# A change to a kernel

A Trainium2 kernel in raw Bass. Each change is traced through the code before it is run; then its result is given, and at the end why.

## The inputs

From the reference program:

~~~python
kernel_name = 'mk_seq_preln_d2_jaxref_r4_1a75cc'
~~~

The reference program's inputs, by name, type and shape:

~~~text
L0_attn_x: float32 [2, 1024, 1024]
L0_attn_wq: float32 [1024, 1024]
L0_attn_wk: float32 [1024, 256]
L0_attn_wv: float32 [1024, 256]
L0_attn_wo: float32 [1024, 1024]
L0_ffn_W_res: float32 [16, 1024]
L0_ffn_W_pre: float32 [4, 1024]
L0_ffn_W_post: float32 [4, 1024]
L0_ffn_H_res_base: float32 [4, 4]
L0_ffn_H_pre_base: float32 [4]
L0_ffn_H_post_base: float32 [4]
L0_ffn_gate: float32 [1]
L0_ffn_W_branch: float32 [256, 256]
L1_attn_Wq: float32 [1024, 1024]
L1_attn_Wk: float32 [1024, 256]
L1_attn_Wv: float32 [1024, 256]
L1_attn_Wo: float32 [1024, 1024]
L1_ffn_W_base: float32 [1024, 1024]
L1_ffn_b_base: float32 [1024]
L1_ffn_W_gate: float32 [8, 1024]
L1_ffn_W_thr: float32 [1024]
L1_ffn_b_thr: float32 [1]
L1_ffn_A_w: float32 [8, 16, 1024]
L1_ffn_B_w: float32 [8, 1024, 16]
~~~

## The kernel

This version passes the check below. Parts that the changes do not touch are left out, as marked.

~~~python
from contextlib import ExitStack, contextmanager
import numpy as np
import concourse.bass as bass
from concourse import mybir
F32 = mybir.dt.float32
F32R = mybir.dt.float32r
BF16 = mybir.dt.bfloat16
ALU = mybir.AluOpType
ACT = mybir.ActivationFunctionType
AX = mybir.AxisListType
P = 128
B, S, D = 2, 1024, 1024
T = B * S
NT = T // P
ST_ = S // P
KC = D // P
HD = 32
NG = 8
GH = 4
BANK = 512
NQC = S // BANK
NX_BUF = 6
NX_AHEAD = 4
LN_EPS = 1e-5
RMS_EPS = 1.1920929e-07
THETA = 10000.0
MASKED = -1e30
N_WCHUNK = 12
ds = bass.ds
UNITS = [(qc, ki) for qc in range(NQC) for ki in range(4 * qc + 4)]
NU = len(UNITS)
DIAGONAL = [e for e, (qc, ki) in enumerate(UNITS) if ki >= 4 * qc]
CHUNK_END = [e for e, (qc, ki) in enumerate(UNITS) if ki == 4 * qc + 3]
def unit_offset(e):
    qc, ki = UNITS[e]
    return max(0, ki * P - qc * BANK)
def score_uses():
    out = []
    for qt in range(ST_):
        for kc in range(qt // 4 + 1):
            n = min(BANK, (qt + 1) * P - kc * BANK)
            m = BANK // n if BANK % n == 0 else 1
            for h in range(0, GH, m):
                out.append((qt, kc, n, tuple(range(h, h + m)), kc == qt // 4))
    return out
USES = score_uses()
SECOND_HALF = [qt for qt, *_ in USES].index(ST_ // 2)
PIECES = 8
def columns(step):
    what, e, _ = step
    n = BANK - unit_offset(e)
    return 2 * max(n, BANK // 2) if what == "ST" else 4 * n
def iteration(full_s=True, proj=True, ahead=False):
    steps = [[("ST", e + 1, 0), ("ST", e + 1, 1), ("PV", e, 0), ("PV", e, 1)] for e in range(NU)]
    steps[-1] = steps[-1][2:]
    after = {step: [] for unit in steps for step in unit}
# ... lines 57 to 95 left out
def prologue():
# ... lines 97 to 104 left out
    for step in order:
        out.append(step)
        if step[0] == "P" and (4, 0) <= step[1:3] <= (5, 0):
            n += 1
            while k * S_STEPS < n * len(USES) and k < len(USES):
                out.append(("S", k))
                k += 1
            if n == S_STEPS:
                out.append(("MT", 0))
    assert k == len(USES)
    return out[PIECES:]
S_STEPS = 3 * PIECES - 5
VALUES = (3, 4)
LO_ORDER = (0, 1, 2, 5)
def bank_plan(order, spare=()):
    last, plan, n, held = {}, {}, 0, None
    for step in order:
        what = step[0]
        if what == "P" and step[-1] == 0:
            held = spare[len([k for k in plan if k[0] == "P"]) % len(spare)] if spare else \
                min((0, 1), key=lambda x: last.get(x, -1))
            plan[step[:-1]] = [None, held, last.get(held, -1)]
        if what == "P" and step[-1] == PIECES - 1:
            plan[step[:-1]][0] = n
            last[held], held = n, None
            n += 1
        if what in ("S", "MT", "VT"):
            bank = min((x for x in (0, 1) if x != held), key=lambda x: last.get(x, -1))
            plan[step] = [n, bank, last.get(bank, -1)]
            last[bank] = n
            n += 1
    return plan, n
def attention(nc, sem, layer, x_in, wqkv, cos_in, sin_in, swap, oT_d):
    kT_d = nc.dram_tensor(f"kT_{layer}", (2, B, NG * HD, S), F32, kind="Internal").ap()
    q_d = nc.dram_tensor(f"q_{layer}", (2, 2, P, S), F32, kind="Internal").ap()
    m_d = nc.dram_tensor(f"rowmax_{layer}", (2, GH * ST_, P), F32, kind="Internal").ap()
    scale = 1.0 / float(np.sqrt(np.float32(HD)))
    s = {n: sem(f"a{layer}_{n}") for n in (
        "const", "table", *(f"xf{i}" for i in range(NX_BUF)), *(f"xl{i}" for i in range(NX_AHEAD)), "stats", "pow", "z_ready", "zT_ready", "zT_hi", "zT_evac",
        "wl0", "wl1", "w_hi", "w_ready", "sh_ready", "sh_free", "roped", "q_hi", "q_lo", "v_ready",
        "k_out", "q_out", "qs00", "qs01", "qs10", "qs11", "ks0", "ks1", "mx_ready", "mT_ready", "m_out", "mr0", "mr1", "st_ready",
        "exp_done", "mask_done", "pv_done", "acc_copied", "norm_done", "vg_ready", "os0", "os1",
        "pool_turn", "sp_turn", "pe_turn")}
    x_first, x_loaded = [s[f"xf{i}"] for i in range(NX_BUF)], [s[f"xl{i}"] for i in range(NX_AHEAD)]
    w_loaded = (s["wl0"], s["wl1"])
    max_row, o_stored = (s["mr0"], s["mr1"]), (s["os0"], s["os1"])
    stacked, k_stacked = [[s[f"qs{i}{c}"] for c in range(2)] for i in range(2)], (s["ks0"], s["ks1"])
    QS, KS = 3 * 16, 3 * 16
    ZT0, W0, SH0, R0, E0, PV0, AC0, N0, ST0, DMA0 = 4, 2, 1, 4, 2, 2, 2, 1, 2, 16
    pro, body, body6, body7 = prologue(), iteration(), iteration(proj=False), iteration(False, False)
    ahead7 = iteration(False, False, True)
    plan_pro, U_PRO = bank_plan(pro, spare=(2, 3, 4, 5))
    plan = {id(order): bank_plan(order)[0] for order in (body, body6, body7, ahead7)}
    U_IT, U_IT6 = bank_plan(body)[1], bank_plan(body6)[1]
    U_BATCH = U_PRO + 6 * U_IT + U_IT6 + 1
    RB = 20
    with ExitStack() as ctx:
        def sb(name, shape, dt=F32):
            return ctx.enter_context(nc.sbuf_tensor(f"a{layer}_{name}", shape, dt))
        ident = sb("ident", [P, P])
        identb = sb("identb", [P, P], BF16)
        negmask = sb("negmask", [P, P], BF16)
        ones = sb("ones", [P, HD])
        nhalf = sb("nhalf", [P, 1])
        cos = sb("cos", [P, S])
        sin = sb("sin", [P, S])
        xin = [sb(f"xin{i}", [P, D]) for i in range(2)]
        stat = [sb(f"stat{i}", [P, 2, 6]) for i in range(2)]
        mv = [sb(f"mv{i}", [P, 4]) for i in range(2)]
        xT = [sb(f"xT_{n}", [P, KC, S], F32R) for n in ("hi", "lo")]
        wraw = [sb(f"wraw{i}", [P, KC, P]) for i in range(2)]
        w = [[sb(f"w_{n}{i}", [P, KC, P], F32R) for n in ("hi", "lo")] for i in range(2)]
        rot = [sb(f"rot{i}", [P, BANK]) for i in range(2)]
        swp = [sb(f"swp{i}", [P, BANK]) for i in range(2)]
        stg = [sb(f"stg_{n}", [P, S], F32R) for n in ("hi", "lo")]
        qst = [sb(f"qst{i}", [P, GH, S], F32R) for i in range(2)]
        kst = [sb(f"kst{i}", [P, S], F32R) for i in range(2)]
        vT = sb("vT", [P, S])
        vall = sb("vall", [P, ST_, NG * HD])
        vg = [sb(f"vg{i}", [P, ST_, HD]) for i in range(2)]
# ... lines 185 to 190 left out
        pst = ctx.enter_context(nc.psum_tensor(f"a{layer}_pst", [P, 2, 2, BANK], F32))
        psh = ctx.enter_context(nc.psum_tensor(f"a{layer}_psh", [P, 2, BANK], F32))
        ppv = ctx.enter_context(nc.psum_tensor(f"a{layer}_ppv", [P, BANK], F32))
        pden = ctx.enter_context(nc.psum_tensor(f"a{layer}_pden", [P, BANK], F32))
        xbuf = [x[:, :] for x in xin] + [p[:, 2 * i:2 * i + 2, :].rearrange("p h n -> p (h n)")
                                         for p in prob for i in range(2)]
        x_next = [x[:, :] for x in xin] + [vT[:, :], wraw[0][:, :, :].rearrange("p k n -> p (k n)")]
        mx_hq = [mx[:, i, :].rearrange("p (h q) -> p h q", q=ST_) for i in range(2)]
        block = ctx.enter_context(nc.Block())
        def bank(i):
            return psh[:, i, :] if i < 2 else pst[:, (i - 2) // 2, i % 2, :]
        def pst_banks(k, half):
            return pst[:, k % 2, half, :]
        def psh_banks(k, half):
            return psh[:, half, :]
        def batches(eng, batch):
            with eng.Fori(0, B - 1) as b:
                batch(b, False)
            batch(B - 1, True)
        def over_groups(b, eng, group, last):
            u0 = 1 + b * U_BATCH + U_PRO
            with eng.Fori(0, NG // 2 - 1) as j:
                for par in range(2):
                    group(body, b, j * 2 + par, j, par, u0 + (j * 2 + par) * U_IT)
            group(body6, b, NG - 2, NG // 2 - 1, 0, u0 + 6 * U_IT)
            group(body7 if last else ahead7, b, NG - 1, NG // 2 - 1, 1, u0 + 6 * U_IT + U_IT6)
        @block.sync
        def _(sp):
            def load_w(n, chunk, par):
                sp.wait_ge(s["w_ready"], n + 1)
                sp.dma_start(wraw[par][:, :, :], wqkv[chunk]).then_inc(w_loaded[par], 16)
            def store_k(b, p):
                sp.wait_ge(s["q_lo"], b * RB + 2 * p + 2)
                for part in range(2):
                    sp.dma_start(kT_d[part, ds(b, 1), p * P:(p + 1) * P, :].rearrange("o p n -> p (o n)"),
                                 stg[part][:, :].bitcast(F32)).then_inc(s["k_out"], 16)
            def stack_queries(u, par, c):
                cols = slice(c * BANK, (c + 1) * BANK)
                for part in range(2):
                    sp.dma_start(q_d[par, part, :, cols], stg[part][:, cols].bitcast(F32)).then_inc(s["q_out"], 16)
                sp.wait_ge(s["q_out"], (u + 1) * 32)
                for row, part in enumerate((0, 1, 0)):
                    sp.dma_start(qst[par][row * HD:(row + 1) * HD, :, cols].bitcast(F32),
                                 q_d[par, part, :, cols].rearrange("(h p) n -> p h n", p=HD))\
                        .then_inc(stacked[par][c], 16)
            def stack_keys(b, g, par):
                for row, part in enumerate((0, 0, 1)):
                    src = kT_d[part, ds(b, 1), ds(g * HD, HD), :].rearrange("o p n -> p (o n)")
                    sp.dma_start(kst[par][row * HD:(row + 1) * HD, :].bitcast(F32), src).then_inc(k_stacked[par], 16)
            def row_max(b, g, par):
                n = b * NG + g
                sp.wait_ge(s["mT_ready"], n + 1)
                sp.dma_start(m_d[par], mT[:, :]).then_inc(s["m_out"], 16)
                sp.wait_ge(s["m_out"], DMA0 + n * 16 + 16)
                sp.dma_start(qst[par][96:97, :, :].rearrange("o h n -> o (h n)").bitcast(F32),
                             m_d[par].rearrange("a (o n) -> o (a n)", o=1)).then_inc(max_row[par], 16)
            def store_o(b, g, qc):
                sp.wait_ge(s["norm_done"], N0 + (b * NG + g) * 2 + qc + 1)
                sp.dma_start(oT_d[ds(g, 1), :, ds(b * ST_ + qc * 4, 4), :].rearrange("o p t n -> p (o t) n"),
                             oT[qc][:, :].rearrange("p (t n) -> p t n", n=P)).then_inc(o_stored[qc], 16)
# ... lines 251 to 261 left out
                        sp.sem_inc(s["sp_turn"], 1)
# ... lines 263 to 273 left out
                            sp.sem_inc(s["sp_turn"], 1)
                        if k >= NX_AHEAD:
                            sp.wait_ge(s["zT_ready"], ZT0 + ((b + 1) * ST_ + k - NX_AHEAD) * 2 + 2)
                            sp.sem_inc(s["sp_turn"], 1)
# ... lines 278 to 290 left out
            def batch(b, last):
                sp.wait_ge(s["zT_ready"], ZT0 + (b + 1) * 2 * ST_)
                sp.sem_inc(s["sp_turn"], 1)
                for p in range(2, 8):
                    load_w(b * N_WCHUNK + p, p, p % 2)
                    if p in (2, 3):
                        store_k(b, p - 2)
                    if p in (4, 7):
                        g = p // 7
                        sp.wait_ge(s["k_out"], b * 64 + 64)
                        sp.sem_inc(s["sp_turn"], 1)
                        sp.wait_ge(s["st_ready"], ST0 + b * NG * 2 * NU)
                        sp.sem_inc(s["sp_turn"], 1)
                        if g == 1:
                            row_max(b, 0, 0)
# ... lines 306 to 316 left out
        def _(pool):
            def reciprocal_deviation(tile, k):
                pool.wait_ge(s["stats"], tile + 1)
                pool.tensor_tensor(mv[k % 2][:, 3:4], mv[k % 2][:, 2:3], nhalf[:, :], ALU.pow).then_inc(s["pow"], 1)
            def copy_v(b, g, par):
                pool.sem_inc(s["pool_turn"], 1)
                pool.tensor_copy(vg[par][:, :, :], vall[:, :, ds(g * HD, HD)]).then_inc(s["vg_ready"], 1)
            def group(order, b, g, gh, par, u):
                n = b * NG + g
                for what, e, *half in order:
                    if what == "ST" and half == [1] and e in DIAGONAL:
                        off = unit_offset(e)
                        pool.wait_ge(s["exp_done"], E0 + (n * NU + e) * 2 + 2)
                        pool.sem_inc(s["pool_turn"], 1)
                        blk = prob[e % 2][:, :, off:off + P]
                        pool.affine_select(out=blk, in_=blk, compare_op=ALU.is_ge, fill=0.0, base=0,
                                           pattern=[[0, GH], [1, P]], channel_multiplier=-1)\
                            .then_inc(s["mask_done"], 1)
                    if what == "XS":
                        reciprocal_deviation((b + 1) * ST_ + e, e)
                if order is body:
                    pool.wait_ge(s["pv_done"], PV0 + n * NU + NU)
                    copy_v(b, g + 2, par)
            pool.memset(ident[:, :], 0.0)
            pool.memset(negmask[:, :], 0.0)
            pool.memset(ones[:, :], 1.0)
            pool.memset(nhalf[:, :], -0.5)
            pool.drain()
            for i in range(2):
                pool.memset(kst[i][96:97, :].bitcast(F32), -1.0)
            pool.drain()
            pool.affine_select(out=ident[:, :], in_=ident[:, :], compare_op=ALU.not_equal, fill=1.0, base=0,
                               pattern=[[-1, P]], channel_multiplier=1)
            pool.affine_select(out=negmask[:, :], in_=negmask[:, :], compare_op=ALU.is_ge, fill=MASKED, base=0,
                               pattern=[[-1, P]], channel_multiplier=1)
            pool.drain()
            pool.tensor_copy(identb[:, :], ident[:, :])
            pool.drain().then_inc(s["const"], 1)
            for k in range(ST_):
                reciprocal_deviation(k, k)
            def batch(b, last):
                pool.wait_ge(s["v_ready"], b * 4 + 4)
                copy_v(b, 0, 0)
                copy_v(b, 1, 1)
                over_groups(b, pool, group, last)
            batches(pool, batch)
        @block.scalar
        def _(act):
            def w_hi(n, half_n, par):
                act.wait_ge(w_loaded[par], half_n * 16 + 16)
                act.wait_ge(s["roped"], 2 * n + 2)
                act.activation(w[par][0][:, :, :], wraw[par][:, :, :], ACT.Copy).then_inc(s["w_hi"], 1)
            def xT_hi(tile, k, banks):
                for half in range(2):
                    act.wait_ge(s["zT_ready"], ZT0 + tile * 2 + half + 1)
                    act.activation(xT[0][:, 4 * half:4 * half + 4, k * P:(k + 1) * P],
                                   banks(k, half).rearrange("p (k n) -> p k n", n=P), ACT.Copy).then_inc(s["zT_hi"], 1)
            def part_hi(n, c):
                act.wait_ge(s["roped"], R0 + 2 * n + c + 1)
                act.activation(stg[0][:, c * BANK:(c + 1) * BANK], rot[c][:, :], ACT.Copy).then_inc(s["q_hi"], 1)
            def group(order, b, g, gh, par, u):
                n = b * NG + g
                for what, k, *part in order:
                    if what == "ST":
                        off = unit_offset(k)
                        half = part[0]
                        if half == 0:
                            act.wait_ge(s["pv_done"], n * NU + k + 1)
                        act.wait_ge(s["st_ready"], ST0 + (n * NU + k) * 2 + half + 1)
                        act.activation(prob[k % 2][:, 2 * half:2 * half + 2, off:], pst[:, half, :, off:],
                                       ACT.Exp, scale=scale).then_inc(s["exp_done"], 1)
                    if what == "PV" and part == [1] and k in CHUNK_END:
                        q = n * 2 + CHUNK_END.index(k)
                        act.wait_ge(s["pv_done"], PV0 + n * NU + k + 1)
# ... lines 391 to 409 left out
            def batch(b, last):
                for p in range(6):
# ... lines 412 to 416 left out
                    if p == 5:
                        act.wait_ge(stacked[0][0], (b * 4 + 1) * QS)
                    if p not in VALUES:
                        for c in range(2 if p < 5 else 1):
                            part_hi(b * N_WCHUNK + p, c)
                over_groups(b, act, group, last)
            batches(act, batch)
        @block.vector
        def _(dve):
            def w_lo(n, par):
                dve.wait_ge(s["w_hi"], n + 1)
                dve.tensor_tensor(w[par][1][:, :, :], wraw[par][:, :, :], w[par][0][:, :, :].bitcast(F32),
                                  ALU.subtract).then_inc(s["w_ready"], 1)
            def statistics(buf, k):
                for i in range(2):
                    dve.bn_stats(stat[k % 2][:, i, :], buf[:, i * BANK:(i + 1) * BANK])
                dve.drain()
                dve.bn_aggr(mv[k % 2][:, 0:2], stat[k % 2][:, :, :])
                dve.drain()
                dve.tensor_scalar(mv[k % 2][:, 2:3], mv[k % 2][:, 1:2], LN_EPS, None, ALU.add)\
                    .then_inc(s["stats"], 1)
            def normalise(tile, buf, k):
                dve.wait_ge(s["pow"], tile + 1)
                dve.tensor_scalar(buf, buf, mv[k % 2][:, 0:1], mv[k % 2][:, 3:4], ALU.subtract, ALU.mult)\
                    .then_inc(s["z_ready"], 1)
            def xT_lo(tile, k, banks):
                for half in range(2):
                    dve.wait_ge(s["zT_hi"], tile * 2 + half + 1)
                    at = (slice(None), slice(4 * half, 4 * half + 4), slice(k * P, (k + 1) * P))
                    dve.tensor_tensor(xT[1][at], banks(k, half).rearrange("p (k n) -> p k n", n=P),
                                      xT[0][at].bitcast(F32), ALU.subtract).then_inc(s["zT_evac"], 1)
            def rotate(u, at, c):
                dve.drain()
                dve.wait_ge(s["sh_ready"], u + 1)
                dve.tensor_tensor(rot[c][:, :], bank(at), cos[:, c * BANK:(c + 1) * BANK], ALU.mult)
                dve.stream_shuffle(swp[c][:, :], bank(at), swap).then_inc(s["sh_free"], 1)
                dve.drain()
                dve.tensor_tensor(swp[c][:, :], swp[c][:, :], sin[:, c * BANK:(c + 1) * BANK], ALU.mult)
                dve.drain()
                dve.tensor_tensor(rot[c][:, :], rot[c][:, :], swp[c][:, :], ALU.add).then_inc(s["roped"], 1)
            def part_lo(r, c):
                cols = slice(c * BANK, (c + 1) * BANK)
                dve.wait_ge(s["q_hi"], r + 1)
                dve.tensor_tensor(stg[1][:, cols], rot[c][:, :], stg[0][:, cols].bitcast(F32), ALU.subtract)\
                    .then_inc(s["q_lo"], 1)
            def maximum(u, at, k):
                qt, kc, n, heads, _ = USES[k]
                m = len(heads)
                dve.wait_ge(s["sh_ready"], u + 1)
                dve.tensor_reduce(mx_hq[kc][:, heads[0]:heads[0] + m, qt],
                                  psh[:, at, 0:m * n].rearrange("p (m n) -> p m n", n=n), AX.X, ALU.max)\
                    .then_inc(s["sh_free"], 1)
            def max_rows(u, at):
                dve.tensor_tensor(mx_hq[0][:, :, 4:], mx_hq[0][:, :, 4:], mx_hq[1][:, :, 4:], ALU.max)\
                    .then_inc(s["mx_ready"], 1)
                dve.wait_ge(s["sh_ready"], u + 1)
                dve.tensor_copy(mT[:, :], psh[0:GH * ST_, at, 0:P]).then_inc(s["sh_free"], 1)
                dve.drain().then_inc(s["mT_ready"], 1)
            def group(order, b, g, gh, par, u):
                n = b * NG + g
                for step in order:
                    what, k = step[:2]
                    if what == "P" and step[-1] == PIECES - 1:
                        i, at, _ = plan[id(order)][step[:-1]]
                        rotate(u + i, at, 0 if k == "next" else k)
                    if what == "S":
                        i, at, _ = plan[id(order)][step]
                        maximum(u + i, at, k)
                    if what == "MT":
                        i, at, _ = plan[id(order)][step]
# ... lines 487 to 510 left out
            dve.drain().then_inc(s["w_ready"], W0)
            dve.drain().then_inc(s["sh_free"], SH0)
            dve.drain().then_inc(s["roped"], R0)
            dve.drain().then_inc(s["norm_done"], N0)
# ... lines 515 to 526 left out
            def batch(b, last):
                w_lo(b * N_WCHUNK + 1, 1)
                for step in pro:
                    what, p = step[:2]
                    if what == "P":
# ... lines 532 to 538 left out
                        if p in VALUES:
                            dve.wait_ge(s["sh_ready"], u + 1)
                            dve.tensor_copy(vT[:, c * BANK:(c + 1) * BANK], bank(at)).then_inc(s["sh_free"], 1)
                            dve.drain().then_inc(s["roped"], 1)
                        else:
                            rotate(u, at, c)
                        if c == 1 and p not in VALUES:
                            for h in range(2 if p < 5 else 1):
                                part_lo(b * RB + 2 * LO_ORDER.index(p) + h, h)
                    if what == "VT":
# ... lines 549 to 551 left out
                        dve.tensor_copy(vall[:, 4 * c:4 * c + 4, (p - VALUES[0]) * P:(p - VALUES[0] + 1) * P],
                                        bank(at).rearrange("p (k n) -> p k n", n=P)).then_inc(s["sh_free"], 1)
                        dve.drain().then_inc(s["v_ready"], 1)
                    if what == "S":
# ... lines 556 to 565 left out
        def _(pe):
            def project(n, u, where, par, c, piece):
                _, at, prev = where
                if piece == 0:
                    pe.wait_ge(s["w_ready"], W0 + n + 1)
                    pe.wait_ge(s["sh_free"], SH0 + u + prev + 1)
                passes = [(k, a, x) for k in range(KC) for a, x in ((0, 0), (0, 1), (1, 0))]
                step = len(passes) // PIECES
                for i in range(piece * step, (piece + 1) * step):
                    k, a, x = passes[i]
                    mm = pe.matmul(bank(at), w[par][a][:, k, :], xT[x][:, k, c * BANK:(c + 1) * BANK],
                                   start=(i == 0), stop=(i == len(passes) - 1))
                if piece == PIECES - 1:
                    mm.then_inc(s["sh_ready"], 1)
            def x_transposes(tile, k, buf, banks, n_banks):
                pe.wait_ge(s["z_ready"], tile + 1)
                for half in range(2):
                    pe.wait_ge(s["zT_evac"], ZT0 + tile * 2 + half + 1 - n_banks)
                    for i in range(4):
                        tr = pe.transpose(banks(k, half)[:, i * P:(i + 1) * P],
                                          buf[:, (4 * half + i) * P:(4 * half + i + 1) * P], ident[:, :])
                    tr.then_inc(s["zT_ready"], 1)
            def row_scores(u, where, par, k):
                _, at, prev = where
                qt, kc, n, heads, last = USES[k]
                pe.wait_ge(s["sh_free"], SH0 + u + prev + 1)
                for i, h in enumerate(heads):
                    mm = pe.matmul(psh[:, at, i * n:(i + 1) * n], qst[par][0:96, h, qt * P:(qt + 1) * P],
                                   kst[par][0:96, kc * BANK:kc * BANK + n], start=True, stop=not last,
                                   skip_group_check=True)
                    if last:
                        mm = pe.matmul(psh[:, at, (i + 1) * n - P:(i + 1) * n], identb[:, :], negmask[:, :],
                                       start=False, stop=True, skip_group_check=True)
                mm.then_inc(s["sh_ready"], 1)
            def transpose_max(n, u, where):
                _, at, prev = where
                pe.wait_ge(s["mx_ready"], n + 1)
                pe.wait_ge(s["sh_free"], SH0 + u + prev + 1)
                pe.transpose(psh[0:GH * ST_, at, 0:P], mx[:, 0, :], ident[:, :]).then_inc(s["sh_ready"], 1)
            def group(order, b, g, gh, par, u):
                n = b * NG + g
                for step in order:
                    what, k = step[:2]
                    if what == "XT":
                        if k == 0:
                            pe.wait_ge(s["sh_free"], SH0 + u)
                            pe.sem_inc(s["pe_turn"], 1)
                        x_transposes((b + 1) * ST_ + k, k, x_next[k % NX_AHEAD], psh_banks, 2)
                    if what == "P" and k == "next":
                        if step[-1] == 0:
                            pe.wait_ge(s["zT_evac"], ZT0 + (b + 2) * 2 * ST_)
                            pe.sem_inc(s["pe_turn"], 1)
                        project((b + 1) * N_WCHUNK, u, plan[id(order)][step[:-1]], 0, 0, step[-1])
                    elif what == "P":
# ... lines 620 to 628 left out
                    if what == "ST":
# ... lines 630 to 635 left out
                        for hh in range(2):
                            mm = pe.matmul(pst[:, half, hh, off:], kst[par][0:97, ki * P:(ki + 1) * P],
                                           qst[par][0:97, 2 * half + hh, qc * BANK + off:(qc + 1) * BANK],
                                           start=True, stop=True)
                        mm.then_inc(s["st_ready"], 1)
                    if what == "PV":
                        qc, ki = UNITS[k]
                        off = unit_offset(k)
                        part = step[2]
                        if part == 0:
                            if k == 0:
                                pe.wait_ge(s["vg_ready"], n + 1)
# ... lines 648 to 670 left out
            def batch(b, last):
                pe.wait_ge(s["exp_done"], E0 + b * NG * NU * 2)
                pe.sem_inc(s["pe_turn"], 1)
                pe.wait_ge(s["zT_evac"], ZT0 + (b + 1) * 2 * ST_)
                pe.sem_inc(s["pe_turn"], 1)
                for step in pro:
# ... lines 677 to 680 left out
                    if what == "VT":
                        _, at, prev = plan_pro[step]
                        c = step[2]
                        if c == 0:
                            pe.wait_ge(s["roped"], R0 + (b * N_WCHUNK + p) * 2 + 2)
                        pe.wait_ge(s["sh_free"], SH0 + u + prev + 1)
                        for k in range(4):
                            tr = pe.transpose(psh[:, at, k * P:(k + 1) * P],
# ... lines 689 to 696 left out
                    if what == "MT":
                        transpose_max(b * NG, u, plan_pro[step])
                pe.wait_ge(s["sh_free"], SH0 + 1 + b * U_BATCH + U_PRO)
                pe.sem_inc(s["pe_turn"], 1)
                over_groups(b, pe, group, last)
            batches(pe, batch)
def output_projection(nc, sem, layer, oT_d, wo, x_in, x_out):
# ... lines 704 to 708 left out
    TURNS = NT // 4
    with ExitStack() as ctx:
        def sb(name, shape, dt=F32):
            return ctx.enter_context(nc.sbuf_tensor(f"o{layer}_{name}", shape, dt))
# ... lines 713 to 717 left out
        pout = ctx.enter_context(nc.psum_tensor(f"o{layer}_pout", [P, 2, 2, BANK], F32))
# ... lines 719 to 721 left out
            def load_w(k):
                sp.dma_start(wraw[k][:, :], wo[k * P:(k + 1) * P, :]).then_inc(w_loaded[k], 16)
            def load_o(i, par):
                sp.wait_ge(s["o_lo"], i + 1)
                sp.dma_start(oraw[par][:, :, :].rearrange("p g (t n) -> p g t n", n=P),
                             oT_d[:, :, ds(i * 2, 2), :].rearrange("g p t n -> p g t n")).then_inc(o_loaded[par], 16)
# ... lines 728 to 734 left out
            def turn(j, more):
                for q in range(4):
                    sp.wait_ge(stored[q % 2], DMA0 + (j * 2 + q // 2) * 16)
                    sp.dma_start(xres[q % 2][:, :], x_in[ds((j * 4 + q) * P, P), :]).then_inc(x_loaded[q % 2], 16)
                    if q % 2 == 1:
                        sp.wait_ge(s["sum"], S0 + (j * 4 + q) * 2)
                        sp.dma_start(x_out[ds((j * 4 + q - 1) * P, P), :], xres[0][:, :]).then_inc(stored[0], 16)
                        if more:
                            load_o(j * 2 + 2 + q // 2, q // 2)
                        sp.wait_ge(s["sum"], S0 + (j * 4 + q) * 2 + 2)
                        sp.dma_start(x_out[ds((j * 4 + q) * P, P), :], xres[1][:, :]).then_inc(stored[1], 16)
# ... lines 746 to 752 left out
            def o_hi(i, i_half, par):
                act.wait_ge(o_loaded[par], i_half * 16 + 16)
                act.wait_ge(s["mm"], M0 - 4 + i * 4)
                act.activation(o[par][0][:, :, :], oraw[par][:, :, :], ACT.Copy).then_inc(s["o_hi"], 1)
# ... lines 757 to 766 left out
        def _(dve):
            def o_lo(i, par):
                dve.wait_ge(s["o_hi"], i + 1)
                dve.tensor_tensor(o[par][1][:, :, :], oraw[par][:, :, :], o[par][0][:, :, :].bitcast(F32),
                                  ALU.subtract).then_inc(s["o_lo"], 1)
# ... lines 772 to 779 left out
            def turn(j, more):
                for q in range(4):
                    if q == 0:
                        o_lo(j * 2 + 1, 1)
                    if q == 2 and more:
                        o_lo(j * 2 + 2, 0)
                    dve.wait_ge(x_loaded[q % 2], (j * 2 + q // 2) * 16 + 16)
                    for half in range(2):
                        cols = slice(half * BANK, (half + 1) * BANK)
                        dve.wait_ge(s["mm"], M0 + (j * 4 + q) * 2 + half + 1)
                        dve.tensor_tensor(xres[q % 2][:, cols], xres[q % 2][:, cols], pout[:, q % 2, half, :],
                                          ALU.add).then_inc(s["sum"], 1)
            with dve.Fori(0, TURNS - 1) as j:
                turn(j, True)
            turn(TURNS - 1, False)
        @block.tensor
        def _(pe):
            pe.sem_inc(s["mm"], M0)
            def turn(j, first=False):
                for q in range(4):
                    par = q // 2
# ... lines 801 to 821 left out
NS = 4
C = D // NS
NL = NS * NS + 2 * NS
SINKHORN_ITERS = 50
TAU = 0.1
def mixing_layer(nc, sem, oT_d, wo, x_in, w24, base24, gate, w_branch, x_out):
# ... lines 828 to 834 left out
    HALF = NS // 2
    with ExitStack() as ctx:
        def sb(name, shape, dt=F32):
            return ctx.enter_context(nc.sbuf_tensor(f"h_{name}", shape, dt))
        ident = sb("ident", [P, P])
# ... lines 840 to 852 left out
        base = sb("base", [P, NL])
# ... lines 854 to 866 left out
        pout = ctx.enter_context(nc.psum_tensor("h_pout", [P, 2, BANK], F32))
        pz = ctx.enter_context(nc.psum_tensor("h_pz", [P, 2, BANK], F32))
        plg = ctx.enter_context(nc.psum_tensor("h_plg", [P, 2, BANK], F32))
        ppre = ctx.enter_context(nc.psum_tensor("h_ppre", [P, BANK], F32))
        py = ctx.enter_context(nc.psum_tensor("h_py", [P, BANK], F32))
        block = ctx.enter_context(nc.Block())
        def lines(buf, axis):
            return buf[:, :, :].rearrange("p t (i j) -> p t i j" if axis == "row" else "p t (i j) -> p t j i", j=NS)
        def spread(v, n=NS):
            return v.unsqueeze(3).broadcast_to([P, NT, v.shape[2], n])
        def tile(buf, t):
            return buf[:, ds(t, 1), :].rearrange("p o n -> p (o n)")
        def turns(eng, turn):
            turn(0, 0, 0, True, False)
            turn(1, 0, 1, True, False)
            with eng.Fori(1, NT // 2 - 1) as j:
                for par in range(2):
                    turn(j * 2 + par, j, par, False, False)
            for par in range(2):
                turn(NT - 2 + par, NT // 2 - 1, par, False, par == 1)
        @block.sync
        def _(sp):
            def load_w(k):
                sp.dma_start(wraw[k], wo[k * P:(k + 1) * P, :]).then_inc(w_loaded[k], 16)
            def load_o(t, j, par):
                sp.wait_ge(s["o_lo"], t + 1)
                sp.dma_start(oraw[:, par, :, :],
                             oT_d[:, :, ds(t, 1), :].rearrange("g p o n -> p g (o n)")).then_inc(o_loaded[par], 16)
            def load_x(t, j, par):
                sp.wait_ge(x_loaded[par], DMA0 + j * 16)
                sp.dma_start(tile(x, t), x_in[ds(t * P, P), :]).then_inc(x_loaded[par], 16)
# ... lines 898 to 919 left out
        def _(pool):
# ... lines 921 to 923 left out
            pool.affine_select(out=ident[:, :], in_=ident[:, :], compare_op=ALU.not_equal, fill=1.0, base=0,
                               pattern=[[-1, P]], channel_multiplier=1).then_inc(s["const"], 1)
            with pool.Fori(0, NT // 2) as j:
                for par in range(2):
# ... lines 928 to 934 left out
            def o_hi(t, j, par):
                act.wait_ge(o_loaded[par], j * 16 + 16)
                act.wait_ge(s["mm"], 2 * t + 2)
                act.activation(o[:, par, 0, :, :], oraw[:, par, :, :], ACT.Copy).then_inc(s["o_hi"], 1)
            def copy_zT(t, par):
                for half in range(2):
                    act.wait_ge(s["logit"], t + 1)
                    act.wait_ge(s["zT_ready"], ZR0 + t * 2 + half + 1)
                    act.activation(zT[par][:, 4 * half:4 * half + 4, :],
                                   pz[:, half, :].rearrange("p (k n) -> p k n", n=P), ACT.Copy).then_inc(s["zT"], 1)
            def copy_logits(t, par):
                act.wait_ge(s["logit"], LG0 + t + 1)
                act.activation(tile(lg, t), plg[:, par, 0:NL], ACT.Copy).then_inc(s["read"], 1)
# ... lines 948 to 956 left out
            def turn(t, j, par, first, last):
                if not last:
                    o_hi(t + 1, j + par, 1 - par)
                if not first or par == 1:
                    copy_zT(t - 1, 1 - par)
                if not first:
                    copy_logits(t - 2, par)
# ... lines 964 to 1005 left out
        def _(dve):
            def o_lo(t, par):
                dve.wait_ge(s["o_hi"], t + 1)
                dve.tensor_tensor(o[:, par, 1, :, :], oraw[:, par, :, :], o[:, par, 0, :, :].bitcast(F32),
                                  ALU.subtract).then_inc(s["o_lo"], 1)
# ... lines 1011 to 1019 left out
            def turn(t, j, par, first, last):
# ... lines 1021 to 1023 left out
                for half in range(2):
                    cols = x[:, ds(t, 1), half * BANK:(half + 1) * BANK].rearrange("p o n -> p (o n)")
                    dve.wait_ge(s["mm"], M0 + 2 * t + half + 1)
                    dve.tensor_tensor(cols, cols, pout[:, half, :], ALU.add).then_inc(s["sum"], 1)
                dve.drain()
                for half in range(2):
# ... lines 1030 to 1033 left out
                dve.drain()
                dve.tensor_scalar(mvt[par][:, 2:3], mvt[par][:, 1:2], LN_EPS, None, ALU.add).then_inc(s["stats"], 1)
                dve.wait_ge(s["rstd"], t + 1)
                dve.tensor_copy(tile(mv, t), mvt[par][:, :])
# ... lines 1038 to 1048 left out
            dve.drain()
            dve.tensor_scalar(rms_e[:, :], rms_e[:, :], RMS_EPS, None, ALU.add).then_inc(s["rms_in"], 1)
            dve.wait_ge(s["rms"], 1)
            dve.wait_ge(s["small"], 64)
# ... lines 1053 to 1064 left out
            dve.tensor_reduce(r64[:, :, :], lines(m, "row"), AX.X, ALU.max)
            dve.drain()
            dve.tensor_tensor(lines(m, "row"), lines(m, "row"), spread(r64[:, :, :]), ALU.subtract)\
                .then_inc(s["e_in"], 1)
            dve.wait_ge(s["e_out"], 2)
            dve.tensor_reduce(r64[:, :, :], lines(e, "row"), AX.X, ALU.add)\
# ... lines 1071 to 1078 left out
            dve.tensor_tensor(lines(m, "row"), lines(m, "row"), spread(r64[:, :, :]), ALU.subtract)
# ... lines 1080 to 1090 left out
            def normalise(axis):
                dve.drain()
                dve.tensor_reduce(r64[:, :, :], lines(m, axis), AX.X, ALU.add)
                dve.drain()
                dve.reciprocal(r64[:, :, :], r64[:, :, :])
                dve.drain()
                dve.tensor_tensor(lines(m, axis), lines(m, axis), spread(r64[:, :, :]), ALU.mult)
# ... lines 1098 to 1107 left out
            def stream(t, n):
                return x[:, ds(t, 1), n * C:(n + 1) * C].rearrange("p o n -> p (o n)")
# ... lines 1110 to 1128 left out
            def project(t, par):
                pe.wait_ge(s["o_lo"], L0 + t + 1)
                for half in range(2):
                    pe.wait_ge(s["sum"], 2 * t + half + 1)
                    passes = [(k, a, b) for k in range(KC) for a, b in ((0, 0), (0, 1), (1, 0))]
                    for i, (k, a, b) in enumerate(passes):
                        mm = pe.matmul(pout[:, half, :], o[:, par, a, k, :], w[:, b, k, half * BANK:(half + 1) * BANK],
                                       start=(i == 0), stop=(i == len(passes) - 1))
                    mm.then_inc(s["mm"], 1)
            def transposes(t, par):
                pe.wait_ge(s["z"], t + 1)
                for half in range(2):
                    pe.wait_ge(s["zT"], 2 * t + half + 1)
                    for k in range(4):
                        tr = pe.transpose(pz[:, half, k * P:(k + 1) * P],
                                          z[par][:, (4 * half + k) * P:(4 * half + k + 1) * P], ident[:, :])
                    tr.then_inc(s["zT_ready"], 1)
            def logits(t, par):
                pe.wait_ge(s["read"], t + 1)
                pe.wait_ge(s["zT"], ZT0 + 2 * t + 2)
                for k in range(KC):
                    mm = pe.matmul(plg[:, par, 0:NL], zT[par][:, k, :], w24_sb[:, k, :],
                                   start=(k == 0), stop=(k == KC - 1))
                mm.then_inc(s["logit"], 1)
            pe.wait_ge(s["const"], 1)
            pe.sem_inc(s["mm"], M0)
# ... lines 1155 to 1170 left out
            def turn(t, j, par, first, last):
                if not (first and par == 0):
                    project(t, par)
                if not first or par == 1:
                    transposes(t - 1, 1 - par)
                if not first:
                    logits(t - 2, par)
# ... lines 1178 to 1209 left out
NE, NR = 8, 16
ER = NE * NR
NX = 256
SCALING = 32.0 / 16.0
MAX_THRESHOLD = 0.125
N_RAW = 2 + KC + 1
def expert_ffn(nc, sem, x_in, w_base, w_small, w_b, bias, b_thr, x_out):
# ... lines 1217 to 1223 left out
    TURNS = NT // 4
    with ExitStack() as ctx:
        def sb(name, shape, dt=F32):
            return ctx.enter_context(nc.sbuf_tensor(f"e_{name}", shape, dt))
        ident = sb("ident", [P, P])
# ... lines 1229 to 1246 left out
        pz = ctx.enter_context(nc.psum_tensor("e_pz", [P, 2, BANK], F32))
        pex = ctx.enter_context(nc.psum_tensor("e_pex", [P, 2, BANK], F32))
        pout = ctx.enter_context(nc.psum_tensor("e_pout", [P, 2, 2, BANK], F32))
        block = ctx.enter_context(nc.Block())
        W = [(w_small[k * P:(k + 4) * P, :].rearrange("(k p) n -> p k n", p=P), 4,
# ... lines 1252 to 1256 left out
        def turns(eng, turn):
            with eng.Fori(0, TURNS - 1) as j:
                turn(j, False)
            turn(TURNS - 1, True)
        @block.sync
        def _(sp):
            def load_x(t, q, j):
                sp.wait_ge(stored[q], DMA0 + j * 16)
                sp.dma_start(x[q][:, :], x_in[ds(t * P, P), :]).then_inc(x_loaded[q], 16)
            def load_w(i):
                src, n, _ = W[i]
                sp.dma_start(wraw[i][:, :].rearrange("p (k n) -> p k n", k=n), src).then_inc(w_loaded[i], 16)
# ... lines 1269 to 1278 left out
            def turn(j, last):
                for q in range(4):
                    sp.wait_ge(s["done"], DN0 + (j * 4 + q) * 2 + 2)
                    sp.dma_start(x_out[ds((j * 4 + q) * P, P), :], x[q][:, :]).then_inc(stored[q], 16)
                    if not last:
                        load_x((j + 1) * 4 + q, q, j + 1)
# ... lines 1285 to 1288 left out
        def _(pool):
# ... lines 1290 to 1292 left out
            pool.affine_select(out=ident[:, :], in_=ident[:, :], compare_op=ALU.not_equal, fill=1.0, base=0,
                               pattern=[[-1, P]], channel_multiplier=1).then_inc(s["const"], 1)
            pool.wait_ge(s["small"], 32)
            def rstd(t, par):
                pool.wait_ge(s["stats"], t + 1)
                pool.tensor_tensor(mv[par][:, 3:4], mv[par][:, 2:3], nhalf[:, :], ALU.pow).then_inc(s["pow"], 1)
            def add_bias(t, q):
                pool.wait_ge(s["z"], t + 1)
                pool.tensor_tensor(x[q][:, :], x[q][:, :], bias_sb[:, :], ALU.add).then_inc(s["xb"], 1)
            rstd(0, 0)
            add_bias(0, 0)
            rstd(1, 1)
            def turn(j, last):
                for q in range(4):
                    if last and q == 3:
                        continue
                    add_bias(j * 4 + q + 1, (q + 1) % 4)
                    if not (last and q == 2):
                        rstd(j * 4 + q + 2, q % 2)
# ... lines 1312 to 1314 left out
            def part_hi(t, par):
                for half in range(2):
                    act.wait_ge(s["zT_ready"], ZR0 + 2 * t + half + 1)
                    act.activation(zT[par][0][:, 4 * half:4 * half + 4, :],
                                   pz[:, half, :].rearrange("p (k n) -> p k n", n=P), ACT.Copy).then_inc(s["zT_hi"], 1)
# ... lines 1320 to 1324 left out
            def experts(t, par):
                act.wait_ge(s["g_in"], t + 1)
                act.activation(ge[:, :], lg[:, :], ACT.Exp).then_inc(s["g_exp"], 1)
                act.wait_ge(s["hwT_ready"], t + 1)
                act.activation(hwT[0][:, :], pex[:, par, NX:NX + P], ACT.Copy).then_inc(s["hw_hi"], 1)
            def turn(j, last):
                for q in range(4):
                    if not (last and q == 3):
                        part_hi(j * 4 + q + 1, (q + 1) % 2)
                    experts(j * 4 + q, q % 2)
            turns(act, turn)
        @block.vector
        def _(dve):
# ... lines 1338 to 1340 left out
            def statistics(t, par, q, jq):
                dve.wait_ge(x_loaded[q], jq * 16 + 16)
                for half in range(2):
                    dve.bn_stats(stat[:, half, :], x[q][:, half * BANK:(half + 1) * BANK])
                dve.drain()
                dve.bn_aggr(mv[par][:, 0:2], stat[:, :, :])
                dve.drain()
                dve.tensor_scalar(mv[par][:, 2:3], mv[par][:, 1:2], LN_EPS, None, ALU.add).then_inc(s["stats"], 1)
            def normalise(t, par, q):
                dve.wait_ge(s["pow"], t + 1)
                dve.wait_ge(s["zT_ready"], 2 * t + 2 + 2)
                dve.tensor_scalar(z[:, :], x[q][:, :], mv[par][:, 0:1], mv[par][:, 3:4],
                                  ALU.subtract, ALU.mult).then_inc(s["z"], 1)
            def part_lo(t, par):
                for half in range(2):
                    dve.wait_ge(s["zT_hi"], 2 * t + half + 1)
                    cols = slice(4 * half, 4 * half + 4)
                    dve.tensor_tensor(zT[par][1][:, cols, :], pz[:, half, :].rearrange("p (k n) -> p k n", n=P),
                                      zT[par][0][:, cols, :].bitcast(F32), ALU.subtract).then_inc(s["zT_lo"], 1)
# ... lines 1360 to 1391 left out
            def expert_lo(t, par):
                dve.wait_ge(s["hw_hi"], t + 1)
                dve.tensor_tensor(hwT[1][:, :], pex[:, par, NX:NX + P], hwT[0][:, :].bitcast(F32), ALU.subtract)\
                    .then_inc(s["hw_lo"], 1)
            def finish(t, par, q):
                dve.wait_ge(s["xb"], t + 1)
                for half in range(2):
                    cols = slice(half * BANK, (half + 1) * BANK)
                    dve.wait_ge(s["out"], 2 * t + half + 1)
                    dve.tensor_tensor(x[q][:, cols], x[q][:, cols], pout[:, par, half, :], ALU.add)\
                        .then_inc(s["done"], 1)
# ... lines 1403 to 1427 left out
        def _(pe):
            THREE = ((0, 0), (0, 1), (1, 0))
            def transposes(t):
                pe.wait_ge(s["z"], t + 1)
                for half in range(2):
                    pe.wait_ge(s["zT_lo"], 2 * t + half + 1)
                    for k in range(4):
                        tr = pe.transpose(pz[:, half, k * P:(k + 1) * P],
                                          z[:, (4 * half + k) * P:(4 * half + k + 1) * P], ident[:, :])
                    tr.then_inc(s["zT_ready"], 1)
            def products(t, par, last=False, first=False):
                pe.wait_ge(s["zT_lo"], ZT0 + 2 * t + 2)
                pe.wait_ge(s["hw_lo"], t + 1)
# ... lines 1441 to 1451 left out
                for half in range(2):
                    pe.wait_ge(s["done"], 2 * t + half + 1)
                    n = 0
                    for k in range(KC):
# ... lines 1456 to 1461 left out
                        if half == 1 and k == KC - 3:
                            pe.wait_ge(s["hw"], t + 1)
                            pe.transpose(pex[:, par, NX:NX + P], hw[:, :], ident[:, :]).then_inc(s["hwT_ready"], 1)
                if first:
                    pe.wait_ge(s["w_lo"], N_RAW)
# ... lines 1467 to 1474 left out
            transposes(0)
            def turn(j, last, first=False):
                for q in range(4):
                    products(j * 4 + q, q % 2, last and q == 3, first and q == 0)
# ... lines 1479 to 1483 left out
def stage(nc):
    taken = []
    def sem(name):
        taken.append(nc.alloc_semaphore(name))
        return taken[-1]
    yield sem
    nc.clear_and_free_semaphores(taken)
    nc.all_engine_barrier()
def build(nc, x, wqkv, rope, wo, ffn0, ffn1, out):
    def scratch(name, shape):
        return nc.dram_tensor(name, shape, F32, kind="Internal").ap()
# ... lines 1495 to 1507 left out
def rope_tables(pair_of, sign_of):
    freq = (1.0 / np.float32(THETA) ** (np.arange(0, HD, 2, dtype=np.float32) / np.float32(HD))).astype(np.float32)
    ang = np.outer(freq[pair_of], np.arange(S, dtype=np.float32)).astype(np.float32)
    cos, sin = np.cos(ang).astype(np.float32), (np.sin(ang) * sign_of[:, None]).astype(np.float32)
    return np.tile(cos, (GH, 1)), np.tile(sin, (GH, 1))
def qkv_layout(wk, wv, wq):
    w = np.concatenate([wk, wq[:, :P], wv, wq[:, P:]], axis=1).reshape(KC, P, N_WCHUNK, P).transpose(2, 1, 0, 3)
    return np.concatenate([w, w[:2]], axis=0)
# ... lines 1516 to 1540 left out
def program(nc, t, out):
    build(nc, t["x"], (t["wqkv0"], t["wqkv1"]), ((t["cos0"], t["sin0"]), (t["cos1"], t["sin1"])),
          (t["wo0"], t["wo1"]), (t["w24"], t["base24"], t["gate"], t["w_branch"]),
          (t["w_base"], t["w_small"], t["w_b"], t["bias"], t["b_thr"]), out)
def kernel(**inputs):
    import concourse.bacc as bacc
    from concourse.bass_utils import run_bass_kernel_spmd
    nc = bacc.Bacc("TRN2", target_bir_lowering=False, num_devices=1)
    arrays = laid_out({n: np.asarray(v) for n, v in inputs.items()})
    aps = {n: nc.dram_tensor(f"in_{n}", v.shape, F32, kind="ExternalInput").ap() for n, v in arrays.items()}
    out = nc.dram_tensor("out", (T, D), F32, kind="ExternalOutput").ap()
    program(nc, aps, out)
    r = run_bass_kernel_spmd(nc, [{f"in_{n}": v for n, v in arrays.items()}], core_ids=[0])
    return r.results[0]["out"].reshape(B, S, D)
~~~

## The check

Each version is built for the chip and then run in the instruction-level simulator with its race detector on. The run must end, and the outputs must be finite and agree with the reference within bounds. A version can fail by a data race, a semaphore race, a deadlock, NaN or inf, wrong values, a read of memory that it has not written, or a refusal by the build. The simulator fills memory that was never written with NaN and refuses most reads of bytes that still belong to an earlier tile. The race detector takes semaphore waits and drains, with what follows from them, as order. Queue order serves between TensorE's matmuls and transposes, except in the row-tile case below; on another engine it does not order a compute instruction's write after an earlier compute instruction's read, whatever the distance. It also counts as data races, when nothing orders them, two engines on one PSUM bank and 32-partition quadrant, reads included; two matmuls from different row tiles of one tiling mode into one bank and quadrant; and two Pool instructions in which different Q7 cores both read or both write the same 16 partitions, the cores being counted from each operand's start partition. A wait on an engine's compute instruction covers its earlier compute instructions. Most reads of SBUF or PSUM bytes last written under another tensor's name are refused, padding included.

## Change 1, to the kernel above

~~~diff
--- before.py
+++ after.py
@@ -144,7 +144,7 @@
         "wl0", "wl1", "w_hi", "w_ready", "sh_ready", "sh_free", "roped", "q_hi", "q_lo", "v_ready",
         "k_out", "q_out", "qs00", "qs01", "qs10", "qs11", "ks0", "ks1", "mx_ready", "mT_ready", "m_out", "mr0", "mr1", "st_ready",
         "exp_done", "mask_done", "pv_done", "acc_copied", "norm_done", "vg_ready", "os0", "os1",
-        "pool_turn", "sp_turn", "pe_turn")}
+        "pool_turn", "dve_turn", "sp_turn", "pe_turn")}
     x_first, x_loaded = [s[f"xf{i}"] for i in range(NX_BUF)], [s[f"xl{i}"] for i in range(NX_AHEAD)]
     w_loaded = (s["wl0"], s["wl1"])
     max_row, o_stored = (s["mr0"], s["mr1"]), (s["os0"], s["os1"])
@@ -162,8 +162,7 @@
         def sb(name, shape, dt=F32):
             return ctx.enter_context(nc.sbuf_tensor(f"a{layer}_{name}", shape, dt))
         ident = sb("ident", [P, P])
-        identb = sb("identb", [P, P], BF16)
-        negmask = sb("negmask", [P, P], BF16)
+        edge = sb("edge", [P, BANK], BF16)
         ones = sb("ones", [P, HD])
         nhalf = sb("nhalf", [P, 1])
         cos = sb("cos", [P, S])
@@ -338,7 +337,7 @@
                     pool.wait_ge(s["pv_done"], PV0 + n * NU + NU)
                     copy_v(b, g + 2, par)
             pool.memset(ident[:, :], 0.0)
-            pool.memset(negmask[:, :], 0.0)
+            pool.memset(edge[:, :], 0.0)
             pool.memset(ones[:, :], 1.0)
             pool.memset(nhalf[:, :], -0.5)
             pool.drain()
@@ -347,10 +346,8 @@
             pool.drain()
             pool.affine_select(out=ident[:, :], in_=ident[:, :], compare_op=ALU.not_equal, fill=1.0, base=0,
                                pattern=[[-1, P]], channel_multiplier=1)
-            pool.affine_select(out=negmask[:, :], in_=negmask[:, :], compare_op=ALU.is_ge, fill=MASKED, base=0,
-                               pattern=[[-1, P]], channel_multiplier=1)
-            pool.drain()
-            pool.tensor_copy(identb[:, :], ident[:, :])
+            pool.affine_select(out=edge[:, BANK - P:], in_=edge[:, BANK - P:], compare_op=ALU.is_ge, fill=MASKED,
+                               base=0, pattern=[[-1, P]], channel_multiplier=1)
             pool.drain().then_inc(s["const"], 1)
             for k in range(ST_):
                 reciprocal_deviation(k, k)
@@ -460,12 +457,19 @@
                 dve.tensor_tensor(stg[1][:, cols], rot[c][:, :], stg[0][:, cols].bitcast(F32), ALU.subtract)\
                     .then_inc(s["q_lo"], 1)
             def maximum(u, at, k):
-                qt, kc, n, heads, _ = USES[k]
+                qt, kc, n, heads, last = USES[k]
                 m = len(heads)
                 dve.wait_ge(s["sh_ready"], u + 1)
-                dve.tensor_reduce(mx_hq[kc][:, heads[0]:heads[0] + m, qt],
-                                  psh[:, at, 0:m * n].rearrange("p (m n) -> p m n", n=n), AX.X, ALU.max)\
-                    .then_inc(s["sh_free"], 1)
+                if last:
+                    dve.sem_inc(s["dve_turn"], 1)
+                    for i, h in enumerate(heads):
+                        scores = psh[:, at, i * n:(i + 1) * n]
+                        part = dve.tensor_tensor_reduce(scores, scores, edge[:, BANK - n:], 1.0, 2 * MASKED,
+                                                        ALU.add, ALU.max, mx_hq[kc][:, h, qt:qt + 1])
+                else:
+                    part = dve.tensor_reduce(mx_hq[kc][:, heads[0]:heads[0] + m, qt],
+                                             psh[:, at, 0:m * n].rearrange("p (m n) -> p m n", n=n), AX.X, ALU.max)
+                part.then_inc(s["sh_free"], 1)
             def max_rows(u, at):
                 dve.tensor_tensor(mx_hq[0][:, :, 4:], mx_hq[0][:, :, 4:], mx_hq[1][:, :, 4:], ALU.max)\
                     .then_inc(s["mx_ready"], 1)
@@ -587,15 +591,12 @@
                     tr.then_inc(s["zT_ready"], 1)
             def row_scores(u, where, par, k):
                 _, at, prev = where
-                qt, kc, n, heads, last = USES[k]
+                qt, kc, n, heads, _ = USES[k]
                 pe.wait_ge(s["sh_free"], SH0 + u + prev + 1)
                 for i, h in enumerate(heads):
                     mm = pe.matmul(psh[:, at, i * n:(i + 1) * n], qst[par][0:96, h, qt * P:(qt + 1) * P],
-                                   kst[par][0:96, kc * BANK:kc * BANK + n], start=True, stop=not last,
+                                   kst[par][0:96, kc * BANK:kc * BANK + n], start=True, stop=True,
                                    skip_group_check=True)
-                    if last:
-                        mm = pe.matmul(psh[:, at, (i + 1) * n - P:(i + 1) * n], identb[:, :], negmask[:, :],
-                                       start=False, stop=True, skip_group_check=True)
                 mm.then_inc(s["sh_ready"], 1)
             def transpose_max(n, u, where):
                 _, at, prev = where
~~~

### Trace

1. Hunks in order.
 - Semaphores: `dve_turn` is added to the attention stage.
 - SBUF: `identb` and `negmask` ([128,128] bf16 each) go, and `edge` ([128,512] bf16) comes.
 - Pool memset: `edge` is zeroed instead of `negmask`.
 - Pool selects: the mask is made in `edge[:, BANK - P:]`, and the `identb` copy and one drain go.
 - `maximum` (VectorE): diagonal uses run one `tensor_tensor_reduce` per head, writing back to `psh` and reducing into `mx_hq[kc][:, h, qt:qt+1]`. Other uses keep `tensor_reduce`.
 - `row_scores` (TensorE): the mask matmul goes, and every score matmul has `stop=True`.

2. Semaphore and space. `dve_turn` is only incremented; no printed line waits on it. The printed name list comes to 53 before and 54 after, far below 256. A diagonal use increments it once. Per group, qt 0 gives n=128, m=4, 1 use; qt 1 gives n=256, m=2, 2 uses; qt 2 gives n=384, m=1, 4 uses; qt 3 gives n=512, 4 uses. That is 11, twice over qt 4..7, so 22 per group and 352 over 16 groups. `st_ready` already takes 16*12*2 = 384 increments plus its offset, so the size is ordinary. SBUF grows by 1024 - 512 = 512 bytes per partition. The full total cannot be formed, since lines 185 to 190 are left out. The printed tensors sum to 179,972 bytes with `edge`; `prob`, as `xbuf` views it, adds 16,384, giving 196,356 of about 212,992. `mx`, `mT`, `oT` and the accumulator copies must fit in the remaining 16.2 KiB, and two 2 KiB `oT` buffers plus 768 bytes of maxima leave about 11.5 KiB for the rest. Nothing printed shows an overflow.

3. Making `edge`. `pool.memset(edge[:, :], 0.0)` writes all 512 columns, two drains follow, then the select reads and writes columns 384..511. Its pattern `[[-1, P]]` with `channel_multiplier=1` computes p - j, keeps 0 where p >= j and puts -1e30 where j > p. That is the old mask: query on the partition, key on the column. The `ident` select beside it touches another tensor, so dropping the drain between `negmask` and the `identb` copy orders nothing still present. The dropped copy read `ident`, and it is gone too. `pool.drain().then_inc(s["const"], 1)` covers both selects. Other readers of `identb` or `negmask` appear in no printed line.

4. Does VectorE see `edge` finished? No wait on `const` by VectorE is printed. The new read follows `dve.wait_ge(s["sh_ready"], u + 1)`, and scores depend on the normalised x. `normalise` has `dve.wait_ge(s["pow"], tile + 1)`, and `pow` is incremented by a Pool instruction issued after the `const` drain. A drain stands between the select and that increment, so the wait covers the write of `edge`. The batch 0 call sites of `normalise` are in lines 515 to 526, left out, but `pe.wait_ge(s["z_ready"], tile + 1)` in `x_transposes` requires those increments before any `xT`, and z_ready comes only from VectorE there. That closes the cross-engine read: VectorE itself passed the `pow` waits earlier in its own queue.

5. Slice alignment. For n=128 the operand is `edge[:, 384:]`, pure mask; for n=256 it is `edge[:, 256:]`, 128 zeros then mask; for n=384 `edge[:, 128:]`; for n=512 `edge[:, 0:]`. The old matmul masked `(i + 1) * n - P:(i + 1) * n`, the last 128 columns of each head. With qt=5, kc=1, n=min(512, 768-512)=256, heads (0,1): head 0 uses columns 0..255 and head 1 uses 256..511, masked in 128..255 and 384..511. These match. The row's own diagonal key is always unmasked, so the maximum is a real score, above the start value 2 * -1e30, which is finite in fp32. `scale` 1.0 changes nothing.

6. Does the output reach the right place? `mx_hq[kc]` is [P, 4, 8]; `[:, h, qt:qt+1]` is [P, 1]. All heads of a use are visited: for (2,3), i=0 maps to h=2, and psh columns start at i * n. The old reduce wrote heads[0]..heads[0]+m-1 at qt, the same set. In the non-last branch m is 1 with n=512, as before.

7. Operand legality. Input 0 and the output are fp32 in PSUM; input 1 is bf16 in SBUF; the reduced output goes to `mx`, whose declaration is left out. The Trainium skill's PSUM page allows VectorE writes of 4-byte dtypes and at most one tensor input from PSUM. Both hold. Start addresses in `edge` are multiples of 256 bytes. There is only one SBUF tensor input, so the two-quadrant hang does not arise. The output overlaps the input exactly at the same elements, and a PSUM operand excludes the two-port mode. The argument order (out, two inputs, scale, scalar, op0, op1, accumulator) is coherent, but the builder's signature is not shown; this is a residual risk.

8. PSUM order. TensorE writes the bank after `sh_free` reaches SH0+u+prev+1 and increments `sh_ready` on the last `mm`. VectorE waits for u+1. `part` is the last head's instruction, and `part.then_inc(s["sh_free"], 1)` gives exactly one increment per use, covering the earlier heads. Is the new VectorE write to `psh` unordered with an earlier VectorE read of that bank, say `stream_shuffle` in `rotate`? That shuffle carries `sh_free`, TensorE waits for it before its matmul, and the `sh_ready` wait follows, so the chain closes. Heads within a use touch disjoint columns. The next TensorE user of the bank waits for this use's `sh_free`, so neither a data race nor a bank conflict opens.

9. Counts on TensorE. When `last` held, `mm` was the mask matmul; now it is the score matmul of the last head. One `sh_ready` increment remains, so `plan` numbers, `U_IT` and `U_BATCH` stay true. Each score matmul has `start=True`, which overwrites; no matmul accumulates onto VectorE's written-back values. The queue order of the removed pair leaves with it.

10. Readers of `mx`. `max_rows` reads `mx_hq[1][:, :, 4:]` on VectorE after the last diagonal use. The VectorE page warns that its pipeline flush is no protection for a same-engine read after write. Here a drain or wait is needed between them; that caller's part is in lines 487 to 510 and 556 to 565, left out. The old last diagonal use (qt=7, kc=1) had the same write, bytes and position, so whatever line orders it also orders the new accumulator write. The separate accumulator read belongs to the same VectorE instruction stream, which a drain covers. The next group's writes to `mx[0]` follow TensorE's transpose through the `sh_ready` wait in `max_rows`, and writes to `mx[1]` follow `dve.drain().then_inc(s["mT_ready"], 1)`.

11. `dve.sem_inc(s["dve_turn"], 1)` sits between the wait and the first reduce. The wait still stands before it in VectorE's stream, so it blocks what follows. No cyclic wait is added.

12. Weighing. The riskiest new access is the in-place VectorE write of `psh` with the `edge` read. It closes by `dve.wait_ge(s["sh_ready"], u + 1)`, the `sh_free` increment on the last head, and the `pow` wait for `edge`. What remains is the builder's acceptance of `tensor_tensor_reduce` and the unprinted lines. No fault is found on the printed lines, and the forecast is a pass.

Verdict before the run: it passes the check (chance of passing: 77 in 100).

### Result

The version passed the check. It also gave the right result on a Trainium2 chip.

## Why change 1 passed

A near version failed with a data race:

~~~text
RaceCondition: Single-core race (core 0)
WRITE(a0_masked) without proper synchronization with prior op WRITE(a0_masked) which is DVE instruction #96, but this WRITE is only synchronized with DVE instructions through #95.
Prior Instruction I-2669 : DVE TENSOR_TENSOR_REDUCE_ADD_MAX out=[dt.bfloat16@a0_masked_set:[[512, 128], [1, 128]], dt.float32@a0_mx_set:[[64, 128], [1, 1]]] in=[dt.float32@a0_psh_set:[[1024, 128], [1, 128]], dt.bfloat16@a0_edge_set+384:[[512, 128], [1, 128]], -2000000000000000000000000000000, 1] isa_opcode=174 verify=True op_name=TENSOR_TENSOR_REDUCE_ADD_MAX rd1_en=True subdim=0 shape=CustomDveShape.TTSS imm2=0.0 row=1 perf_max=0 stateful=False 
[cut]
~~~

From that version to this one:

~~~diff
--- before.py
+++ after.py
@@ -164,5 +164,4 @@
         ident = sb("ident", [P, P])
         edge = sb("edge", [P, BANK], BF16)
-        masked = sb("masked", [P, BANK], BF16)
         ones = sb("ones", [P, HD])
         nhalf = sb("nhalf", [P, 1])
@@ -465,7 +464,7 @@
                     dve.sem_inc(s["dve_turn"], 1)
                     for i, h in enumerate(heads):
-                        part = dve.tensor_tensor_reduce(masked[:, 0:n], psh[:, at, i * n:(i + 1) * n],
-                                                        edge[:, BANK - n:], 1.0, 2 * MASKED, ALU.add, ALU.max,
-                                                        mx_hq[kc][:, h, qt:qt + 1])
+                        scores = psh[:, at, i * n:(i + 1) * n]
+                        part = dve.tensor_tensor_reduce(scores, scores, edge[:, BANK - n:], 1.0, 2 * MASKED,
+                                                        ALU.add, ALU.max, mx_hq[kc][:, h, qt:qt + 1])
                 else:
                     part = dve.tensor_reduce(mx_hq[kc][:, heads[0]:heads[0] + m, qt],
~~~

The easiest place to break was the elementwise result that each per-head reduction must write. Here it goes in place: `scores = psh[:, at, i * n:(i + 1) * n]` is both output and first input, so the heads of one use write disjoint columns. The accumulators `mx_hq[kc][:, h, qt:qt + 1]` are also distinct.

A bank is reused only through the chain. `part.then_inc(s["sh_free"], 1)` on the last head meets TensorE's `pe.wait_ge(s["sh_free"], SH0 + u + prev + 1)`. The matmuls then increment `sh_ready`, and VectorE waits for it. A wait on an engine's compute instruction covers its earlier compute instructions, so one increment covers all heads.

The near version wrote every head to `masked[:, 0:n]` with nothing between the reductions. Its message names two writes of `masked`. The prior one, #96, reads `psh` from offset 0 with 128 columns and `edge+384`, which fits qt 0, head 0. The later write is cut off and is likely head 1's. It was synchronised only through #95.

The deciding rule is the check's, confirmed by the message: on VectorE, queue order alone does not order these two writes. No printed line reads `masked`, so harm on a chip from that version is doubtful and not run.

The trace in hindsight. The forecast was right. Step 8 decided it: "Heads within a use touch disjoint columns", plus the `sh_free` to `sh_ready` chain; step 6 gave the separate accumulator columns. The 54 semaphores, 22 diagonal uses per group, 352 in all, and 179,972 printed bytes recount correctly. Step 10 rested on left-out lines for the order between the last diagonal use and `max_rows`, arguing from the old write's position. Step 2's space estimate and step 7's argument order were open too. The pass settles that the order in step 10 satisfies the checker, that the tensors fit, and that the builder accepts `tensor_tensor_reduce`; the chip run gave the right result.

To carry over. When a reduction is replaced by several VectorE instructions that each also write an elementwise result, check where those results land: a scratch shared by back-to-back instructions needs a drain or wait, while disjoint slices inside an already synchronised bank do not.
